# A change to a kernel

A Trainium2 kernel in raw Bass. Each change is traced through the code before it is run; then its result is given, and at the end why.

## The inputs

From the reference program:

~~~python
kernel_name = 'mk_gnn_resnorm_d1_gnn_r8_3df9fb'
_drawn_inputs = setup_inputs
def setup_inputs(seed: int=0):
    np.random.seed(seed)
    _w = jnp.asarray
    def _rec_inputs():
        import jax
        import jax.numpy as jnp
        _gk = jax.random.key(seed)
        x = -0.0006008 + 1.001 * jax.random.normal(jax.random.fold_in(_gk, 1), (6250, 128), jnp.float32)
        src = jax.random.randint(jax.random.fold_in(_gk, 2), (100000,), 0, 6250, jnp.int32)
        dst = jax.random.randint(jax.random.fold_in(_gk, 3), (100000,), 0, 6250, jnp.int32)
        _o = jnp.argsort(dst, stable=True)
        src = src[_o]
        dst = dst[_o]
        edge_attr_128 = 0.000167468 + 1.0002 * jax.random.normal(jax.random.fold_in(_gk, 11), (100000, 128), jnp.float32)
        return (x, src, dst, edge_attr_128)
    x, src, dst, edge_attr_128 = _rec_inputs()
    def _L0_gnn_setup():
        import jax, jax.numpy as jnp
        import numpy as np
        N_NODES = 2500
        N_EDGES = 40000
        D = 128
        LN_EPS = 1e-05
        key = jax.random.key(seed)
        k1, k2, k3, k4 = jax.random.split(key, 4)
        x = jax.random.normal(k1, (N_NODES, D), dtype=jnp.float32)
        edge_index = jax.random.randint(k2, (2, N_EDGES), 0, N_NODES, dtype=jnp.int64)
        edge_attr = jax.random.normal(k3, (N_EDGES, D), dtype=jnp.float32)
        W = jax.random.normal(k4, (3 * D, D), dtype=jnp.float32) / np.sqrt(3 * D)
        b = jnp.zeros((D,), dtype=jnp.float32)
        gamma = jnp.ones((D,), dtype=jnp.float32)
        beta = jnp.zeros((D,), dtype=jnp.float32)
        return {'x': x, 'edge_index': edge_index, 'edge_attr': edge_attr, 'W': W, 'b': b, 'gamma': gamma, 'beta': beta}
    _L0_gnn_all = _L0_gnn_setup()
    _L0_gnn_in = {k: v for k, v in _L0_gnn_all.items() if k in ('W', 'b', 'gamma', 'beta')}
    del _L0_gnn_all
    return {'x': x, 'src': src, 'dst': dst, 'edge_attr_128': edge_attr_128, 'L0_gnn_W': _L0_gnn_in['W'], 'L0_gnn_b': _L0_gnn_in['b'], 'L0_gnn_gamma': _L0_gnn_in['gamma'], 'L0_gnn_beta': _L0_gnn_in['beta']}
def setup_inputs(seed=0):
    import zlib
    import numpy as np
    out = dict(_drawn_inputs(seed))
    spreads = {'L0_gnn_b': (0.0, 0.1), 'L0_gnn_gamma': (1.0, 0.2), 'L0_gnn_beta': (0.0, 0.1)}
    factors = {}
    for name, (base, spread) in spreads.items():
        noise = np.random.default_rng([zlib.crc32(name.encode()), seed]).standard_normal(out[name].shape)
        drawn = base * np.exp(spread * noise) if base else spread * noise
        out[name] = jnp.asarray(drawn.astype(out[name].dtype))
    for name, factor in factors.items():
        out[name] = (out[name] * factor).astype(out[name].dtype)
    return out
~~~

## The kernel

This version passes the check below. Parts that the changes do not touch are left out, as marked.

~~~python
import concourse.bass as bass
from concourse import mybir
from contextlib import ExitStack
F32 = mybir.dt.float32
BF16 = mybir.dt.bfloat16
I32 = mybir.dt.int32
ALU = mybir.AluOpType
ACT = mybir.ActivationFunctionType
AX = mybir.AxisListType
P = 128
D = 128
LN_EPS = 1e-5
COLS = 8
# ... lines 14 to 16 left out
RING = 4
UNIT = 256
UJ = UNIT // P
SJ = 2 * UJ
AHEAD = 3
LEAD = 26
HS_RING = 8
FETCH = 4
# ... lines 25 to 31 left out
def bass_gnn_resnorm(nc, x, src, dst, edge, W, b, gamma, beta, out):
# ... lines 33 to 39 left out
    BK = NB + 1
# ... lines 41 to 49 left out
    PAIRS = 4
    LOOPED = -(-(FUSED + FETCH) // PAIRS) * PAIRS
# ... lines 52 to 59 left out
    assert (FUSED + FETCH) % 2 == 0 and FIRST_FULL - 1 + STEPS <= NG and C % DC == 0 and DU * DV >= BK
    tabB = nc.dram_tensor("tabB", (NB * P, 3 * D), BF16)
    near = nc.dram_tensor("near", (NG, GE), BF16)
    rows = nc.dram_tensor("rows", (E + BK * UNIT + 2 * GE, ROW), F32)
# ... lines 64 to 71 left out
    with ctx:
        def sb(name, shape, dt=F32):
            return ctx.enter_context(nc.sbuf_tensor(name, shape, dt))
        def sem(name):
            return ctx.enter_context(nc.semaphore(name))
        def sems(name, n):
            return [sem(f"{name}{i}") for i in range(n)]
        bank = [ctx.enter_context(nc.psum_tensor(f"bank{i}", [P, 512], F32)) for i in range(8)]
        iota_row = sb("iota_row", [P, P])
        iota_col = sb("iota_col", [P, 1])
        iota_list = sb("iota_list", [P, NLIST])
        iota_blk = sb("iota_blk", [P, BK], BF16)
        ident = sb("ident", [P, P])
        ident_bf = sb("ident_bf", [P, P], BF16)
        before = sb("before", [P, P], BF16)
        not_before = sb("not_before", [P, P], BF16)
        pick = sb("pick", [P, 2 * NR - 1], BF16)
        ones_f = sb("ones_f", [P, P])
# ... lines 90 to 117 left out
        cnt = sb("cnt", [NR, BK])
        cum = sb("cum", [NR, BK])
        room_of = sb("room_of", [P, BK])
        r_ent = sb("r_ent", [P, 4])
        end_at = sb("end_at", [P, BK])
        start = sb("start", [P, BK])
        pad_at = sb("pad_at", [P, BK])
        pad_i = sb("pad_i", [1, BK], I32)
        full_i = sb("full_i", [1, BK], I32)
# ... lines 127 to 132 left out
        x_in = sb("x_in", [P, NB, D])
# ... lines 134 to 136 left out
        SUMS, TABA, HS, PRE = NB * ROW, NB * 3 * D // 2, HS_RING // 2 * SJ * ROW, 2 * SJ * D
        room = sb("room", [P, BK * C // 2])
        onehot = room[:].bitcast(BF16).rearrange("p (b c) -> p b c", b=BK)
# ... lines 140 to 142 left out
        hs_low = [hs_room[:, k * SJ * ROW:(k + 1) * SJ * ROW].rearrange("p (j c) -> p j c", j=SJ) for k in range(HS_RING // 2)]
        pre_room = room[:, SUMS + TABA + HS:SUMS + TABA + HS + PRE]
        pre = [pre_room[:, k * SJ * D:(k + 1) * SJ * D].rearrange("p (j d) -> p j d", j=SJ) for k in range(2)]
        selT_room = room[:, SUMS + TABA + HS + PRE:SUMS + TABA + HS + PRE + 512].bitcast(BF16)
        selT = [selT_room[:, k * SJ * P:(k + 1) * SJ * P] for k in range(2)]
        assert SUMS + TABA + HS + PRE + 512 <= BK * C // 2
# ... lines 149 to 153 left out
        fl_i = small[0:NR, 2 * NB:2 * NB + 2 * BK].bitcast(I32).rearrange("p (v b) -> p v b", v=2)
        at0 = 2 * NB + 2 * BK
# ... lines 156 to 161 left out
        reached = small[:, at1:at1 + 4 * BK].rearrange("p (c b) -> p c b", c=4)
        at2 = at1 + 4 * BK
        only = small[:, at2:at2 + 4 * NB].rearrange("p (c b) -> p c b", c=4)
# ... lines 165 to 193 left out
        y2 = p1[:, 0:NB * D].rearrange("p (t d) -> p t d", t=NB)
        near_bc = sb("near_bc", [P, RING, GE], BF16)
        turn = sb("turn", [P, 2 * HALF + GE + RING * COLS * BK // 2])
        eT = [turn[:, h * HALF:(h + 1) * HALF] for h in range(2)]
        hot_dT = [turn[:, 2 * HALF + h * HALF:2 * HALF + (h + 1) * HALF].bitcast(BF16) for h in range(2)]
        hot_room = turn[:, 2 * HALF + GE:2 * HALF + GE + RING * COLS * BK // 2].bitcast(BF16)
        hot = [hot_room[:, k * COLS * BK:(k + 1) * COLS * BK].rearrange("p (j b) -> p j b", j=COLS) for k in range(RING)]
# ... lines 201 to 203 left out
        prod = sb("prod", [P, COLS, BK])
# ... lines 205 to 207 left out
        late = sb("late", [P, NB * P])
        xT = late
        sel = [late[:, k * SJ * P:(k + 1) * SJ * P].rearrange("p (j n) -> p j n", j=SJ) for k in range(RING)]
        sel_top = [late[:, k * SJ * P:(k + 1) * SJ * P].bitcast(BF16).rearrange("p (j n h) -> p j n h", j=SJ, h=2)[:, :, :, 1] for k in range(RING)]
        MSG = RING * SJ * P
        msg_room = late[:, MSG:MSG + 2 * SJ * ROW].rearrange("p (k j c) -> p k j c", k=2, j=SJ)
        JUNK = MSG + 2 * SJ * ROW
        junk_room = late[:, JUNK:JUNK + 2 * SJ * D]
        MORE_HS = JUNK + 2 * SJ * D
        hs_high = [late[:, MORE_HS + k * SJ * ROW:MORE_HS + (k + 1) * SJ * ROW].rearrange("p (j c) -> p j c", j=SJ) for k in range(HS_RING // 2)]
        hs = hs_low + hs_high
        assert MORE_HS + HS_RING // 2 * SJ * ROW <= NB * P
        junk = [junk_room[:, k * SJ * D:(k + 1) * SJ * D].rearrange("p (j d) -> p j d", j=SJ) for k in range(2)]
        b_rows = late[:, 0:RING * COLS * 3 * D // 2].bitcast(BF16).rearrange("p (k j c) -> p k j c", k=RING, j=COLS)
        b_part = late[:, 0:RING * COLS * 3 * D // 2].bitcast(BF16).rearrange("p (k j v d) -> p k j v d", k=RING, j=COLS, v=3)
        b_whole = turn[:, 2 * HALF:2 * HALF + HALF].rearrange("p (j d) -> p j d", j=4)
        dst_i = near_bc[:].rearrange("p k e -> p (k e)").bitcast(I32)[:, 0:C]
        dst_idx = sb("dst_idx", [P, RING, COLS], I32)
        ssq = sb("ssq", [P, 2, SJ])
        std = sb("std", [P, 2, SJ])
        rstd = sb("rstd", [P, 2, SJ])
        CH = 7
        NCH = NB // CH
        ACT_CHUNKS = (2, 4)
        STD_LAG = 3
        y = sums[:, :, 0:D]
        y_small = p1[:, NB * D:NB * (D + 11)]
        ystat = y_small[:, 0:NB * 6].rearrange("p (t c) -> p t c", t=NB)
        ymv = y_small[:, NB * 6:NB * 8].rearrange("p (t c) -> p t c", t=NB)
        ystd = y_small[:, NB * 8:NB * 9]
        yrstd = y_small[:, NB * 9:NB * 10]
        yshift = y_small[:, NB * 10:NB * 11]
        E_BANK, H_BANK, T_BANK, A_BANK, O_BANK = 1, 2, 4, 5, 7
        ranks_ps = bank[0][:, 0:BK]
        turned = bank[T_BANK][:].bitcast(BF16)[:, 0:SJ * P]
        o_ps = [bank[k][:, 0:2 * ROW].rearrange("p (v c) -> p v c", v=2) for k in (O_BANK, H_BANK)]
        s_iota = sem("iotas_made")
        s_zero = sem("pool_constants_made")
        s_const = sem("dve_constants_made")
        s_idx_in = sem("src_loaded")
        s_dst_in = sem("dst_loaded")
        s_w = sem("weights_loaded")
        s_v = sem("vectors_loaded")
        s_x = sems("x_part_loaded", 6)
        s_xl = sem("x_last_loaded")
        s_dve = sem("dve_chain")
        s_wc = sem("weights_centred")
        s_bias = sem("bias_centred")
        s_idx_f = sem("indices_as_float")
        s_idx_t = sem("indices_turned")
        s_col = sem("index_columns_read")
        s_digit = sem("block_digits_made")
        s_dcnt = sem("digits_counted")
        s_spread = sem("digit_counts_spread")
        s_tot = sem("blocks_totalled")
        s_hot = sem("counting_onehot_made")
        s_cnt = sem("edges_counted")
        s_cnt_r = sem("counts_read")
        s_cum = sem("counts_summed")
        s_base = sem("starts_made")
        s_win = sem("windows_found")
        s_wbc = sem("windows_turned")
        s_wi = sem("windows_known")
        s_near = sem("window_offsets_made")
        s_near_st = sem("window_offsets_stored")
        s_xt = sem("x_turned")
        s_xc = sem("xT_copied")
        s_bm = sem("b_multiplied")
        s_bhi = sem("b_high_made")
        s_br = sem("b_rest_made")
        s_bmid = sem("b_mid_made")
        s_blo = sem("b_low_made")
        s_tab = sems("b_stored", 4)
        s_pads = sem("pads_known")
        s_fill = sem("pads_filled")
        s_l0 = sem("units_by_group_known")
        s_lt = sem("units_by_group_turned")
        s_lr = sem("unit_of_each_place_known")
        s_lb = sem("unit_of_each_place_spread")
        s_fill0 = sem("last_pad_filled")
        s_l1 = sem("list_rows_made")
        s_l2 = sem("list_rows_picked")
        s_l3 = sem("list_entries_made")
        s_l4 = sem("list_entries_turned")
# ... lines 292 to 306 left out
        hot_made = sem("block_onehot_made")
        h_done = sem("edges_multiplied")
        rank_mm = sem("ranks_summed")
        rank_read = sem("ranks_read")
        rank_sum = sem("ranks_reduced")
        pos_ready = sem("positions_made")
        lo_ready = sem("node_numbers_staged")
        st_ready = sem("rows_staged")
        st_free = sems("rows_scattered", RING)
        dst_t = sem("dst_turned")
        dsti_ready = sem("dst_indices_made")
        b_ready = sems("b_rows_gathered", RING)
        hs_ready = sems("hs_loaded", HS_RING)
        n_sel = sem("selectors_made")
        n_selT = sem("selectors_turned")
        n_selTc = sem("selT_copied")
        n_a = sem("a_rows_selected")
        n_pre = sem("pre_made")
        n_ssq = sem("squares_summed")
        n_std = sem("std_made")
        n_rs = sem("rstd_made")
        n_msg = sem("messages_made")
        n_o = sem("messages_summed")
        n_run = sem("runs_made")
        f_gain = sem("sums_times_gain")
        f_lift = sem("x_and_lift_added")
        f_eb = sem("edges_times_lift")
        f_add = sem("terms_added")
        f_st = sem("final_stats")
        f_mv = sem("final_mean_and_variance")
        f_sd = sem("final_std")
        f_sc = sem("final_scales")
        f_ya = sem("act_final_rows")
        f_yd = sem("dve_final_rows")
        f_out = sem("output_stored")
        H2 = NG // 2
        COUNTED = {4: (0, 17), 5: (17, 33), 6: (33, H2), 8: (H2, H2 + 17), 9: (H2 + 17, H2 + 33), 10: (H2 + 33, NG)}
        A_AT, LIST_AT = 11, 12
        assert A_AT + NQ <= LEAD - 1 and LIST_AT + 10 <= LEAD - FETCH
        U0 = 5
        U1 = (NG - 1) // RING - 1
        def below(n, d, lim):
            return isinstance(n, int) and n + d < lim
        def group_trips(eng, step):
            for g in range(RING * U0):
                step(g, g % RING, g // RING)
            with eng.Fori(U0, U1) as u:
                for k in range(RING):
                    step(u * RING + k, k, u)
# ... lines 356 to 372 left out
        def drain_trips(eng, n_trips, step):
            first = LOOPED // PAIRS
            for s in range(FUSED, LOOPED):
                step(s, s % HS_RING, s // HS_RING * 2, None, lambda lag: True)
            with eng.Fori(first, n_trips + (first - 1)) as i:
                for c in range(PAIRS):
                    step(i * PAIRS + c, c, i, None, lambda lag: True)
            for t in range(-PAIRS, 3):
                step((n_trips + first) * PAIRS + t, t % PAIRS, n_trips + first + t // PAIRS, None, lambda lag, t=t: t + lag < 0)
# ... lines 382 to 384 left out
        def hs_at(s, c, q, r, lag):
            if isinstance(s, int):
# ... lines 387 to 397 left out
        def o_at(s, c, lag):
            if isinstance(s, int):
# ... lines 400 to 414 left out
        def _(sp):
# ... lines 416 to 418 left out
            for i in range(6):
                sp.dma_start(x_in[:, 8 * i:8 * i + 8, :], x_v[:, 8 * i:8 * i + 8, :]).then_inc(s_x[i], 16)
            sp.wait_ge(s_zero, 1)
            sp.dma_start(x_in[0:N_LAST, NB - 1, :], x[(NB - 1) * P:N, :]).then_inc(s_xl, 16)
            def load_edges(g, k):
                last = isinstance(g, int) and g == NG - 1
# ... lines 425 to 446 left out
            def load_pair(s, c, q, r, drained=False):
                kk, _ = hs_at(s, c, q, r, FETCH)
# ... lines 449 to 452 left out
                for v in range(2):
                    sp.dma_start(hs[kk][:, v * UJ:(v + 1) * UJ, :],
                                 rows_ap[bass.ds(at[v], UNIT), :].rearrange("(p j) c -> p j c", j=UJ)).then_inc(hs_ready[kk], 16)
            with sp.If_eq(groups_without_window(sp), 0):
# ... lines 457 to 463 left out
                def step(g, k, u):
                    if not (isinstance(g, int) and g + AHEAD >= NG):
                        kk = slot(k, AHEAD)
                        if not below(g, 0, 1):
                            sp.wait_ge(e_turned, 2 * g)
                        load_edges(g + AHEAD, kk)
# ... lines 470 to 472 left out
                        load_window(g + AHEAD, kk)
                    if isinstance(g, int) and g == 1:
                        sp.wait_ge(s_pads, 1)
                        fill_pad(NB - 1)
                    if isinstance(g, int) and 1 <= g and 4 * g - 4 < NB - 1:
# ... lines 478 to 494 left out
            with sp.Else():
# ... lines 496 to 498 left out
                def step(g, k, u):
                    if not (isinstance(g, int) and g + AHEAD >= NG):
# ... lines 501 to 519 left out
            for c in range(NCH):
                lo, hi = c * CH, (c + 1) * CH
                by_act = sum(a <= c for a in ACT_CHUNKS)
                if c in ACT_CHUNKS:
# ... lines 524 to 526 left out
                if c < NCH - 1:
                    sp.dma_start(out_v[:, lo:hi, :], y2[:, lo:hi, :]).then_inc(f_out, 16)
                else:
                    sp.dma_start(out_v[:, lo:hi - 1, :], y2[:, lo:hi - 1, :]).then_inc(f_out, 16)
                    sp.dma_start(out[(NB - 1) * P:N, :], y2[0:N_LAST, hi - 1, :]).then_inc(f_out, 16)
            sp.wait_ge(f_out, 16 * (NCH + 1))
        @block.gpsimd
        def _(pool):
            nc.gpsimd.iota(iota_row[:], [[1, P]], base=0, channel_multiplier=0,
# ... lines 536 to 538 left out
            nc.gpsimd.memset(x_in[:, NB - 1, :], 0.0).then_inc(s_zero, 1)
            nc.gpsimd.memset(ones_f[:], 1.0).then_inc(s_iota, 1)
# ... lines 541 to 543 left out
            nc.gpsimd.iota(iota_blk[:], [[1, BK]], base=0, channel_multiplier=0,
# ... lines 545 to 568 left out
            with pool.Else():
# ... lines 570 to 580 left out
                def step(g, k, u):
                    if not (isinstance(g, int) and g + 2 >= NG):
# ... lines 583 to 588 left out
            for c in range(NCH):
                yc = y[:, c * CH:(c + 1) * CH, :]
                nc.gpsimd.tensor_tensor(yc, yc, gain[:].unsqueeze(1).to_broadcast([P, CH, D]), ALU.mult).then_inc(f_gain, 1)
        @block.tensor
        def _(pe):
            pe.wait_ge(s_const, 1)
            pe.wait_ge(s_iota, 11)
            def turn_indices(v, banks):
                for j in range(COLS):
                    o = bank[banks[j // 4]][:, 0:4 * NG].rearrange("p (j g) -> p j g", j=4)
                    mm = pe.transpose(o[:, j % 4, :], idx_f[:, v, j // 4 * HALF + j % 4:(j // 4 + 1) * HALF:4], ident[0:NG, 0:NG])
# ... lines 600 to 602 left out
            def x_turn(q):
# ... lines 604 to 610 left out
                for t in range(n):
                    mm = pe.transpose(bank[4 + q % 2][:, t * P:(t + 1) * P], x_in[:, 4 * q + t, :], ident[:])
# ... lines 613 to 629 left out
            def count_groups(lo, hi):
                pe.wait_ge(s_hot, 1 if hi <= NG // 2 else 2)
                pe.wait_ge(s_br, NQ)
                for g in range(lo, hi):
                    mm = pe.matmul(bank[O_BANK][0:NR, 0:BK * COLS], pick[:, NR - 1 - g:2 * NR - 1 - g],
                                   onehot[:, :, g * COLS:(g + 1) * COLS], start=(g == 0), stop=(g == NG - 1))
                if hi == NG:
                    mm.then_inc(s_cnt, 1)
            def sum_counts():
                pe.wait_ge(s_cnt_r, 1)
                pe.matmul(bank[T_BANK][0:NR, 0:BK], upto[0:NR, 0:NR], cnt[:], start=True, stop=True).then_inc(s_cum, 1)
            x_turn(0)
            for q in range(NQ):
                if q + 1 < NQ:
                    x_turn(q + 1)
                if q == 0:
                    pe.wait_ge(s_wc, 1)
                b_mult(q)
                if q == 6:
                    count_digits()
                if q == 8:
                    pe.wait_ge(s_spread, 1)
                    pe.matmul(bank[3][:, 0:DU * DV], ones_f[0:DM, :], spread.rearrange("p u v -> p (u v)"), start=True, stop=True).then_inc(s_tot, 1)
                    pe.wait_ge(s_win, 1)
                    pe.matmul(bank[2][:, 0:2 * NG + 2], ones_f[0:NG, :], w_diag[:], start=True, stop=True).then_inc(s_wbc, 1)
            pe.wait_ge(s_base, 1)
            pe.wait_ge(s_wi, 1)
            pe.matmul(ranks_ps, ones_f[0:1, :], start[0:1, :], start=True, stop=False, skip_group_check=True)
            def ranks(g, k):
                pe.wait_ge(hot_made, g + 1)
                if not below(g, 0, 1):
                    pe.wait_ge(rank_read, g)
                    for j in range(COLS):
                        pe.matmul(ranks_ps, not_before[:], hot[slot(k, -1)][:, j, :], start=False, stop=False, skip_group_check=True)
                for j in range(COLS):
                    mm = pe.matmul(ranks_ps, before[:], hot[k][:, j, :], start=False, stop=(j == COLS - 1), skip_group_check=True)
                mm.then_inc(rank_mm, 1)
            def turn_edges(g, k, u, h):
                if h == 0:
                    pe.wait_ge(e_ready[k], u * 16 + 16)
                if not below(2 * g + h, 0, 1):
                    pe.wait_ge(eT_ready, 2 * g + h)
                for t in range(4):
                    j = 4 * h + t
                    mm = pe.transpose(bank[E_BANK][:, t * P:(t + 1) * P], e_sb[:, k, j * D:(j + 1) * D], ident[:])
                mm.then_inc(e_turned, 1)
            def a_mult(q):
                n = min(4, NB - 4 * q)
                if q == 0:
                    pe.wait_ge(s_bias, 1)
                if q >= 2:
                    pe.wait_ge(s_ar, q - 1)
                for t in range(n):
                    pe.matmul(bank[A_BANK + q % 2][:, t * D:(t + 1) * D], xT[:, (4 * q + t) * P:(4 * q + t + 1) * P], wc[:, 0, :],
                              start=(t == 0), stop=False, skip_group_check=True)
                for t in range(n):
                    mm = pe.matmul(bank[A_BANK + q % 2][:, t * D:(t + 1) * D], ones_f[0:1, :], bc[0:1, :], start=False, stop=(t == n - 1),
                                   skip_group_check=True)
                mm.then_inc(s_am, 1)
            def turn_units():
                pe.wait_ge(s_l0, 1)
                pe.matmul(bank[T_BANK][0:1, 0:NR], t_now, ident[0:NR, 0:NR], start=True, stop=True).then_inc(s_lt, 1)
            def spread_places():
                pe.wait_ge(s_lr, 1)
                pe.matmul(bank[T_BANK][:, 0:NLIST], ones_f[0:1, :], r_row, start=True, stop=True)
                for c in range(4):
                    mm = pe.matmul(bank[O_BANK][:, c:c + 1], r_row[:, c * P:(c + 1) * P], ones_f[0:1, 0:1], start=True, stop=True)
# ... lines 697 to 702 left out
            def turn_entries():
                pe.wait_ge(s_l3, 1)
                for v in range(2):
                    for c in range(4):
                        mm = pe.matmul(bank[(T_BANK, O_BANK)[v]][0:1, c * P:(c + 1) * P], ent[:, v, c:c + 1], ident[:], start=True, stop=True)
                mm.then_inc(s_l4, 1)
            regs = [pe.alloc_register(f"pe_blk{v}") for v in range(2)]
            def sum_tile(s, c, jj, drained=False):
                kk, o = slot(c, -2), o_ps[o_at(s, c, -2) if drained else 0]
                if jj == 0:
                    pe.wait_ge(n_msg, s - 1)
                    lag = 3 if drained and not (isinstance(s, int) and s < FUSED + 2) else 2
                    if not below(s, -2, 1):
                        pe.wait_ge(n_run, 2 * (s - lag))
                mm = pe.matmul(o[:, jj // UJ, :], sel[kk][:, jj, :], msg_room[:, kk % 2, jj, :],
                               start=(jj % UJ == 0), stop=(jj % UJ == UJ - 1))
                if jj == SJ - 1:
                    mm.then_inc(n_o, 1)
            def sum_pair(s, c, drained=False):
                for jj in range(SJ):
                    sum_tile(s, c, jj, drained)
            def turn_selectors(s, c):
# ... lines 725 to 727 left out
                for j in range(SJ):
                    mm = pe.transpose(turned[:, j * P:(j + 1) * P], sel_top[slot(c, 1)][:, j, :], ident_bf[:])
                mm.then_inc(n_selT, 1)
            def select_tile(s, c, at, jj):
# ... lines 732 to 736 left out
                for part in range(3):
                    mm = pe.matmul(bank[A_BANK + b2][:, jj * D:(jj + 1) * D], selT[b2][:, jj * P:(jj + 1) * P],
                                   tabA[:, bass.ds(at[jj // UJ], 1), part, :], start=(part == 0), stop=(part == 2))
                if jj == SJ - 1:
                    mm.then_inc(n_a, 1)
            def select_a(s, c, at):
                for jj in range(SJ):
                    select_tile(s, c, at, jj)
            with pe.If_eq(groups_without_window(pe), 0):
                def edge_tile(g, k, h, t):
                    if t == 0:
                        pe.wait_ge(eT_ready, 2 * g + h + 1)
                        if not below(g, 0, 1):
                            pe.wait_ge(st_ready, 2 * g + h - 1)
                    o = bank[H_BANK + h][:, t * D:(t + 1) * D]
                    pe.matmul(o, eT[h][:, t * P:(t + 1) * P], wc[:, 2, :], start=(t == 0), stop=False, skip_group_check=True)
                    if h == 0 and t == 0:
                        pe.wait_ge(hdt_made, g + 1)
                        pe.wait_ge(w_ready[k], g // RING * 32 + 32)
                    pick_t = hot_dT[k % 2][0:WR, (4 * h + t) * P:(4 * h + t + 1) * P]
                    mm = pe.matmul(o, pick_t, win[0:WR, k, h, :], start=False, stop=(t == 3), skip_group_check=True)
                    if t == 3:
                        mm.then_inc(h_done, 1)
                ranks(0, 0)
                def step(g, k, u):
                    for h in range(2):
                        s, c, q, r = pair_of(g, h)
                        if not below(s, 1, 0):
                            if below(s, 0, 0):
                                pe.wait_ge(s_list, 1)
                                pe.wait_ge(s_alo, NQ)
                            at = entry(pe, regs, blk_i, s + 1, NB - 1)
                        summing, selecting = not below(s, -2, 0), not below(s, 1, 0)
                        turn_edges(g, k, u, h)
                        if summing:
                            sum_tile(s, c, 0)
                            sum_tile(s, c, 1)
                        if selecting:
                            turn_selectors(s, c)
                        if h == 0 and not (isinstance(g, int) and g == NG - 1):
                            ranks(g + 1, slot(k, 1))
                        edge_tile(g, k, h, 0)
                        if summing:
                            sum_tile(s, c, 2)
                        edge_tile(g, k, h, 1)
                        if summing:
# ... lines 783 to 787 left out
                        if selecting:
                            for jj in range(1, SJ):
# ... lines 790 to 796 left out
                            turn_units()
                        if t == LIST_AT + 5:
                            spread_places()
                        if t == LIST_AT + 7:
                            pick_rows()
                        if t == LIST_AT + 9:
                            turn_entries()
                        if A_AT <= t < A_AT + NQ:
                            a_mult(t - A_AT)
                every_group(step)
            with pe.Else():
                pe.wait_ge(s_idx_f, 2)
                pe.wait_ge(s_col, 1)
                turn_indices(1, (2, 3)).then_inc(dst_t, 1)
                count_groups(0, NG // 2)
                count_groups(NG // 2, NG)
                sum_counts()
                turn_units()
                spread_places()
                pick_rows()
                turn_entries()
                for q in range(NQ):
                    a_mult(q)
                ranks(0, 0)
                def step(g, k, u):
                    for h in range(2):
                        turn_edges(g, k, u, h)
                        if h == 0 and not (isinstance(g, int) and g == NG - 1):
                            ranks(g + 1, slot(k, 1))
                        pe.wait_ge(eT_ready, 2 * g + h + 1)
                        if below(g, 0, 1):
                            pe.wait_ge(dsti_ready, 1)
                        else:
                            pe.wait_ge(st_ready, 2 * g + h - 1)
                        for t in range(4):
                            mm = pe.matmul(bank[H_BANK + h][:, t * D:(t + 1) * D], eT[h][:, t * P:(t + 1) * P], wc[:, 2, :],
                                           start=True, stop=True)
                        mm.then_inc(h_done, 1)
                group_trips(pe, step)
                def step(s, c, q, r, on):
                    if on(1):
                        at = entry(pe, regs, blk_i, s + 1, NB - 1)
                    if on(-2):
                        sum_pair(s, c)
                    if on(1):
                        turn_selectors(s, c)
                        select_a(s, c, at)
                pe.wait_ge(s_list, 1)
                pair_trips(pe, step)
            pe.wait_ge(st_ready, 2 * NG)
            def step(s, c, q, r, on):
                if on(1):
                    at = entry(pe, regs, blk_i, s + 1, NB - 1)
                    turn_selectors(s, c)
                if on(-2):
                    sum_pair(s, c, True)
                if on(1):
                    select_a(s, c, at)
            drain_trips(pe, trip_count(pe), step)
        @block.scalar
        def _(act):
            act.dma_start(w_sb, W.rearrange("(t p) d -> p t d", p=P)).then_inc(s_w, 16)
            act.dma_start(vecs[:, 1, :], gamma.partition_broadcast(P)).then_inc(s_v, 16)
            act.dma_start(vecs[:, 0, :], b.partition_broadcast(P)).then_inc(s_v, 16)
            act.dma_start(vecs[:, 2, :], beta.partition_broadcast(P)).then_inc(s_v, 16)
            act.dma_start(idx_rows[0:NG - 2, 1, :], dst[0:(NG - 2) * GE].rearrange("(g e) -> g e", e=GE)).then_inc(s_dst_in, 16)
            act.dma_start(idx_rows[NG - 2:NG - 1, 1, :], dst[(NG - 2) * GE:(NG - 1) * GE].rearrange("(g e) -> g e", g=1)).then_inc(s_dst_in, 16)
            act.dma_start(idx_rows[NG - 1:NG, 1, :], dst[E - GE:E].rearrange("(g e) -> g e", g=1)).then_inc(s_dst_in, 16)
            def x_copy(q):
                n = min(4, NB - 4 * q)
                act.wait_ge(s_xt, q + 1)
                nc.scalar.copy(xT[:, 4 * q * P:(4 * q + n) * P], bank[4 + q % 2][:, 0:n * P]).then_inc(s_xc, 1)
            def b_high(q):
                n = min(4, NB - 4 * q)
                act.wait_ge(s_bm, q + 1)
                if q >= 4:
                    act.wait_ge(s_tab[q % 4], 16 * (q // 4))
                nc.scalar.copy(b_st[:, q % 4, 0:n, 0, :], bank[6 + q % 2][:, 0:n * D].rearrange("p (t d) -> p t d", t=n)).then_inc(s_bhi, 1)
            def b_mid(q):
                n = min(4, NB - 4 * q)
                act.wait_ge(s_br, q + 1)
                nc.scalar.copy(b_st[:, q % 4, 0:n, 1, :], b_left[:, q % 2, 0:n, :]).then_inc(s_bmid, 1)
# ... lines 879 to 914 left out
            def squares(s, c):
# ... lines 916 to 919 left out
                for j in range(SJ):
# ... lines 921 to 975 left out
            for c in range(NCH + STD_LAG):
                if c < NCH:
                    for t in range(c * CH, (c + 1) * CH):
                        a = nc.scalar.activation(y2[:, t, :], lift[:], ACT.Copy, scale=sums[:, t, D:ROW])
                    a.then_inc(f_eb, 1)
                d = c - STD_LAG
                if d >= 0:
                    act.wait_ge(f_mv, d + 1)
                    lo, hi = d * CH, (d + 1) * CH
                    nc.scalar.activation(ystd[:, lo:hi], ymv[:, lo:hi, 1], ACT.Sqrt, bias=eps[:]).then_inc(f_sd, 1)
                if d - 1 in ACT_CHUNKS:
                    act.wait_ge(f_sc, d)
                    for t in range((d - 1) * CH, d * CH):
                        a = nc.scalar.activation(y2[:, t, :], y[:, t, :], ACT.Identity, bias=yshift[:, t:t + 1],
# ... lines 990 to 992 left out
        def _(dve):
# ... lines 994 to 999 left out
            nc.vector.tensor_scalar(ident[:], iota_row[:], iota_col[:], None, ALU.is_equal).then_inc(s_const, 1)
            nc.vector.tensor_scalar(ident_bf[:], iota_row[:], iota_col[:], None, ALU.is_equal)
            nc.vector.tensor_scalar(before[:], iota_row[:], iota_col[:], None, ALU.is_gt)
            nc.vector.tensor_scalar(not_before[:], iota_row[:], iota_col[:], None, ALU.is_le)
            nc.vector.tensor_scalar(upto, iota_row[:], iota_col[:], None, ALU.is_ge)
# ... lines 1005 to 1012 left out
            nc.vector.tensor_reduce(same_col, ident[0:DM, 0:DM].rearrange("p (u c) -> p c u", c=DC), AX.X, ALU.add)
            link(nc.vector.tensor_reduce(same_u[:, 0:DU], ident[0:DM, 0:DM].rearrange("p (u c) -> p u c", c=DC), AX.X, ALU.add))
# ... lines 1015 to 1018 left out
            link(nc.vector.tensor_tensor(wc[:], w_sb, w_mean[:].unsqueeze(2).to_broadcast([P, 3, D]), ALU.subtract))
# ... lines 1020 to 1022 left out
            nc.vector.tensor_tensor(wc[:], wc[:], sgn[:].unsqueeze(1).to_broadcast([P, 3, D]), ALU.mult).then_inc(s_wc, 1)
# ... lines 1024 to 1054 left out
            def repeats(lo, hi):
                for d in range(1, COLS):
                    m = COLS - d
                    eq = same[:, 0:(hi - lo) * m].rearrange("p (g j) -> p g j", j=m)
                    link(nc.vector.tensor_tensor(eq, hv[:, lo:hi, d:COLS], hv[:, lo:hi, 0:m], ALU.is_equal))
                    link(nc.vector.tensor_tensor(dv[:, lo:hi, d:COLS], dv[:, lo:hi, d:COLS], eq, ALU.add))
# ... lines 1061 to 1081 left out
            for h in range(2):
                nc.vector.tensor_scalar(w_diag[:, h * NG:(h + 1) * NG], ident[0:NG, 0:NG], w_low[:, h:h + 1], 3.0, ALU.mult, ALU.mult)
# ... lines 1084 to 1094 left out
            link(nc.vector.memset(dup[:], 0.0))
            repeats(0, 14)
            b_step(7)
            dve.wait_ge(s_dcnt, 1)
            link(nc.vector.tensor_tensor(diagonal, bank[1][0:DM, 0:DV * DC].rearrange("p (v c) -> p v c", v=DV),
                                         same_col.unsqueeze(1).to_broadcast([DM, DV, DC]), ALU.mult))
            link(nc.vector.tensor_reduce(col_counts, diagonal, AX.X, ALU.add))
            nc.vector.tensor_tensor(spread, u_step.unsqueeze(2).to_broadcast([DM, DU, DV]),
                                    col_counts.unsqueeze(1).to_broadcast([DM, DU, DV]), ALU.mult).then_inc(s_spread, 1)
            b_step(8)
            b_step(9)
            dve.wait_ge(s_tot, 1)
            link(nc.vector.tensor_scalar(room_of[:], bank[3][:, 0:BK], float(UNIT), None, ALU.add))
            link(nc.vector.tensor_tensor_scan(end_at[:], room_of[:], room_of[:], 0.0, ALU.add, ALU.bypass))
            nc.vector.tensor_tensor(start[:], end_at[:], room_of[:], ALU.subtract).then_inc(s_base, 1)
            nc.vector.tensor_scalar(pad_i[:], end_at[0:1, :], float(-UNIT), None, ALU.add).then_inc(s_pads, 1)
            dve.wait_ge(s_wbc, 1)
            link(nc.vector.tensor_copy(w_i[:], bank[2][0:1, 0:2 * NG + 1]))
            nc.vector.tensor_tensor(w_i[0:1, 2 * NG:2 * NG + 1], w_i[0:1, 2 * NG:2 * NG + 1], bank[2][0:1, 2 * NG + 1:2 * NG + 2], ALU.add).then_inc(s_wi, 1)
            b_step(10)
            def block_onehot(g, k):
                if not below(g, 0, RING):
                    dve.wait_ge(rank_mm, g - 2)
                nc.vector.tensor_tensor(hot[k], iota_blk[:].unsqueeze(1).to_broadcast([P, COLS, BK]),
                                        hi_bf[:, bass.ds(g * COLS, COLS)].unsqueeze(2).to_broadcast([P, COLS, BK]),
                                        ALU.is_equal).then_inc(hot_made, 1)
            block_onehot(0, 0)
            b_step(11)
            block_onehot(1, 1)
            b_step(12)
            b_step(13)
            def final_vectors():
                link(nc.vector.tensor_tensor(gain[:], gb, sgn[:], ALU.mult))
                link(nc.vector.tensor_scalar(floor[:], gain[:], GAIN_MIN, None, ALU.max))
                link(nc.vector.reciprocal(floor[:], floor[:]))
                link(nc.vector.scalar_tensor_tensor(floor[:], beta_bc, -(float(D) ** -0.5), floor[:], ALU.mult, ALU.mult))
                link(nc.vector.tensor_scalar(floor[:], floor[:], -U_MAX, U_MAX, ALU.max, ALU.min))
                link(nc.vector.tensor_scalar(gain[:], gain[:], float(D) ** 0.5, None, ALU.mult))
                nc.vector.scalar_tensor_tensor(lift[:], gain[:], -U_MAX, beta_bc, ALU.mult, ALU.max)
            def count_onehot(h, lo, hi):
                half = slice(h * C // 2, (h + 1) * C // 2)
                for bk in range(lo, hi):
                    a = nc.vector.tensor_scalar(onehot[:, bk, half], hi_bf[:, half], float(bk), None, ALU.is_equal)
                if hi == BK:
                    a.then_inc(s_hot, 1)
            def read_counts():
                dve.wait_ge(s_cnt, 1)
                nc.vector.tensor_reduce(cnt[:], bank[O_BANK][0:NR, 0:BK * COLS].rearrange("p (b j) -> p b j", j=COLS),
                                        AX.X, ALU.add).then_inc(s_cnt_r, 1)
            def list_rows():
                dve.wait_ge(s_cum, 1)
                link(nc.vector.tensor_copy(cum[:], bank[T_BANK][0:NR, 0:BK]))
# ... lines 1147 to 1158 left out
            def list_places():
# ... lines 1160 to 1167 left out
                link(nc.vector.tensor_tensor(units, by_four, behind[:, 0:STEPS].unsqueeze(2).to_broadcast([1, STEPS, 4]), ALU.add))
                link(nc.vector.tensor_tensor(too_far, units, done_by.unsqueeze(2).to_broadcast([1, STEPS, 4]), ALU.is_ge))
# ... lines 1170 to 1184 left out
            def list_entries():
                nc.vector.tensor_scalar(pad_at[:], end_at[:], float(-UNIT), None, ALU.add)
                nc.vector.memset(reached[:, :, NB:BK], 0.0)
                dve.wait_ge(s_l2, 1)
                picked = bank[T_BANK][:, 0:8 * NB].rearrange("p (c v b) -> p c v b", c=4, v=2)
                link(nc.vector.tensor_tensor(reached[:, :, 0:NB], picked[:, :, 0, :], r_ent[:].unsqueeze(2).to_broadcast([P, 4, NB]), ALU.is_le))
                link(nc.vector.tensor_reduce(ent[:, 0, :], reached[:, :, 0:NB], AX.X, ALU.add))
                nc.vector.tensor_scalar(ent[:, 0, :], ent[:, 0, :], -1.0, None, ALU.add)
                link(nc.vector.tensor_tensor(only, reached[:, :, 0:NB], reached[:, :, 1:BK], ALU.subtract))
# ... lines 1194 to 1218 left out
            def rank_products(g, k):
# ... lines 1220 to 1222 left out
                nc.vector.tensor_tensor(prod[:], hot[k], ranks_ps.unsqueeze(1).to_broadcast([P, COLS, BK]), ALU.mult).then_inc(rank_read, 1)
# ... lines 1224 to 1241 left out
            def add_pair(s, c, q, r):
                b2, kk = c % 2, hs_at(s, c, q, r, 0)[0]
# ... lines 1244 to 1246 left out
                    dve.wait_ge(n_msg, s - 1)
                nc.vector.tensor_tensor(pre[b2], bank[A_BANK + b2][:].rearrange("p (j d) -> p j d", j=SJ),
                                        hs[kk][:, :, 0:D], ALU.add).then_inc(n_pre, 1)
            def root_inverse(s, c):
                b2 = (c - 1) % 2
                dve.wait_ge(n_std, s)
                if not below(s, -1, 2):
                    dve.wait_ge(n_msg, s - 2)
                nc.vector.reciprocal(rstd[:, b2, :], std[:, b2, :]).then_inc(n_rs, 1)
            def messages(s, c):
                b2 = (c - 1) % 2
                dve.wait_ge(n_rs, s)
                if not below(s, -1, 2):
                    dve.wait_ge(n_o, s - 2)
                for j in range(SJ):
                    a = nc.vector.scalar_tensor_tensor(msg_room[:, b2, j, 0:D], pre[b2][:, j, :], rstd[:, b2, j:j + 1],
                                                       floor[:], ALU.mult, ALU.max)
                a.then_inc(n_msg, 1)
            def selectors(s, c, q, r):
                kk, hk = slot(c, 2), hs_at(s, c, q, r, 2)
                dve.wait_ge(hs_ready[hk[0]], hk[1] * 32)
                if not below(s, 2, RING):
                    dve.wait_ge(n_o, s + 3 - RING)
                nc.vector.tensor_tensor(sel[kk], iota_row[:].unsqueeze(1).to_broadcast([P, SJ, P]),
                                        hs[hk[0]][:, :, D].unsqueeze(2).to_broadcast([P, SJ, P]), ALU.is_equal).then_inc(n_sel, 1)
            after_setup = chain[0]
            dve.wait_ge(s_wi, 1)
            with dve.If_eq(groups_without_window(dve), 0):
                def dst_selectors(g, k, u):
                    dve.wait_ge(n_ready[k], u * 16 + 16)
                    if not below(g, 0, 2):
                        dve.wait_ge(h_done, 2 * g - 2)
                    nc.vector.tensor_scalar(hot_dT[k % 2], near_bc[:, k, :], third[:], None, ALU.is_equal).then_inc(hdt_made, 1)
                dst_selectors(0, 0, 0)
                rank_products(0, 0)
                rank_sums(0)
                positions(0, 0, 0)
                def step(g, k, u):
                    last = isinstance(g, int) and g == NG - 1
                    k1, u1 = slot(k, 1), u + (k + 1) // RING
                    for h in range(2):
                        s, c, q, r = pair_of(g, h)
                        if not below(s, -3, 0):
                            at = entry(dve, regs, blk_i, s - 3, NB - 1)
                            add_run(s, c, at, 0)
                        if not below(s, -1, 0):
                            root_inverse(s, c)
                        if not below(s, -3, 0):
                            add_run(s, c, at, 1)
# ... lines 1296 to 1320 left out
                    if g < 4:
                        count_onehot(g // 2, g % 2 * BK // 2, BK // 2 if g % 2 == 0 else BK)
# ... lines 1323 to 1340 left out
            with dve.Else():
# ... lines 1342 to 1355 left out
                for h in range(2):
                    count_onehot(h, 0, BK)
# ... lines 1358 to 1372 left out
                def step(g, k, u):
                    last = isinstance(g, int) and g == NG - 1
                    k1, u1 = slot(k, 1), u + (k + 1) // RING
                    if not (isinstance(g, int) and g + 2 >= NG):
# ... lines 1377 to 1381 left out
                    if not (isinstance(g, int) and g + 2 >= NG):
                        kk = (k + 2) % RING
                        if not below(g, 2, RING):
                            dve.wait_ge(b_ready[kk], (u + (k + 2) // RING) * 16 * COLS)
                        dst_numbers(g + 2, kk)
# ... lines 1387 to 1414 left out
                    if on(0):
                        add_pair(s, c, q, r)
                    if on(2):
                        selectors(s, c, q, r)
                pair_trips(dve, step)
            def step(s, c, q, r, on):
                if on(-3):
                    at = entry(dve, regs, blk_i, s - 3, NB - 1)
                if on(0):
                    add_pair(s, c, q, r)
                if on(-3):
                    add_run(s, c, at, 0, True)
                if on(-1):
                    root_inverse(s, c)
                if on(-3):
                    add_run(s, c, at, 1, True)
                if on(-1):
                    messages(s, c)
                if on(2):
                    selectors(s, c, q, r)
            drain_trips(dve, trip_count(dve), step)
            for c in range(NCH + 1):
                if c < NCH:
                    yc, y2c = y[:, c * CH:(c + 1) * CH, :], y2[:, c * CH:(c + 1) * CH, :]
                    dve.wait_ge(f_eb, c + 1)
                    nc.vector.tensor_tensor(y2c, y2c, x_in[:, c * CH:(c + 1) * CH, :], ALU.add).then_inc(f_lift, 1)
                    dve.wait_ge(f_lift, c + 1)
                    dve.wait_ge(f_gain, c + 1)
                    nc.vector.tensor_tensor(yc, yc, y2c, ALU.add).then_inc(f_add, 1)
                    dve.wait_ge(f_add, c + 1)
                    for t in range(c * CH, (c + 1) * CH):
                        a = nc.vector.bn_stats(ystat[:, t, :], y[:, t, :])
                    a.then_inc(f_st, 1)
                    dve.wait_ge(f_st, c + 1)
                    for t in range(c * CH, (c + 1) * CH):
                        a = nc.vector.bn_aggr(ymv[:, t, :], ystat[:, t, :])
                    a.then_inc(f_mv, 1)
                if c > 0:
                    lo, hi = (c - 1) * CH, c * CH
                    dve.wait_ge(f_sd, c)
                    link(nc.vector.reciprocal(yrstd[:, lo:hi], ystd[:, lo:hi]))
                    nc.vector.scalar_tensor_tensor(yshift[:, lo:hi], ymv[:, lo:hi, 0], -1.0, yrstd[:, lo:hi],
                                                   ALU.mult, ALU.mult).then_inc(f_sc, 1)
                    if c - 1 not in ACT_CHUNKS:
                        for t in range(lo, hi):
                            a = nc.vector.tensor_scalar(y2[:, t, :], y[:, t, :], ymv[:, t, 0:1], yrstd[:, t:t + 1],
                                                        ALU.subtract, ALU.mult)
                        a.then_inc(f_yd, 1)
_INS = ['x', 'src', 'dst', 'edge_attr_128', 'L0_gnn_W', 'L0_gnn_b', 'L0_gnn_gamma', 'L0_gnn_beta']
_OUTS = [((6250, 128), 'float32')]
def kernel(**inputs):
    import numpy as _np
    import concourse.bacc as _bacc
# ... lines 1468 to 1475 left out
    for i, (shape, dtype) in enumerate(_OUTS):
# ... lines 1477 to 1482 left out
~~~

## The check

Each version is built for the chip and then run in the instruction-level simulator with its race detector on. The run must end, and the outputs must be finite and agree with the reference within bounds. A version can fail by a data race, a semaphore race, a deadlock, NaN or inf, wrong values, a read of memory that it has not written, or a refusal by the build. The simulator fills memory that was never written with NaN and refuses most reads of bytes that still belong to an earlier tile. The race detector takes semaphore waits and drains, with what follows from them, as order. Queue order serves between TensorE's matmuls and transposes, except in the row-tile case below; on another engine it does not order a compute instruction's write after an earlier compute instruction's read, whatever the distance. It also counts as data races, when nothing orders them, two engines on one PSUM bank and 32-partition quadrant, reads included; two matmuls from different row tiles of one tiling mode into one bank and quadrant; and two Pool instructions in which different Q7 cores both read or both write the same 16 partitions, the cores being counted from each operand's start partition. A wait on an engine's compute instruction covers its earlier compute instructions. Most reads of SBUF or PSUM bytes last written under another tensor's name are refused, padding included.

## Change 1, to the kernel above

~~~diff
--- before.py
+++ after.py
@@ -239,6 +239,7 @@
         yshift = y_small[:, NB * 10:NB * 11]
         E_BANK, H_BANK, T_BANK, A_BANK, O_BANK = 1, 2, 4, 5, 7
         ranks_ps = bank[0][:, 0:BK]
+        iota_ps = bank[0][:, 128:128 + P]
         turned = bank[T_BANK][:].bitcast(BF16)[:, 0:SJ * P]
         o_ps = [bank[k][:, 0:2 * ROW].rearrange("p (v c) -> p v c", v=2) for k in (O_BANK, H_BANK)]
         s_iota = sem("iotas_made")
@@ -265,6 +266,8 @@
         s_cnt_r = sem("counts_read")
         s_cum = sem("counts_summed")
         s_base = sem("starts_made")
+        s_begun = sem("ranks_begun")
+        s_iota_ps = sem("iota_in_psum")
         s_win = sem("windows_found")
         s_wbc = sem("windows_turned")
         s_wi = sem("windows_known")
@@ -654,7 +657,7 @@
                     pe.matmul(bank[2][:, 0:2 * NG + 2], ones_f[0:NG, :], w_diag[:], start=True, stop=True).then_inc(s_wbc, 1)
             pe.wait_ge(s_base, 1)
             pe.wait_ge(s_wi, 1)
-            pe.matmul(ranks_ps, ones_f[0:1, :], start[0:1, :], start=True, stop=False, skip_group_check=True)
+            pe.matmul(ranks_ps, ones_f[0:1, :], start[0:1, :], start=True, stop=False, skip_group_check=True).then_inc(s_begun, 1)
             def ranks(g, k):
                 pe.wait_ge(hot_made, g + 1)
                 if not below(g, 0, 1):
@@ -757,6 +760,7 @@
                     mm = pe.matmul(o, pick_t, win[0:WR, k, h, :], start=False, stop=(t == 3), skip_group_check=True)
                     if t == 3:
                         mm.then_inc(h_done, 1)
+                pe.wait_ge(s_iota_ps, 1)
                 ranks(0, 0)
                 def step(g, k, u):
                     for h in range(2):
@@ -817,6 +821,7 @@
                 turn_entries()
                 for q in range(NQ):
                     a_mult(q)
+                pe.wait_ge(s_iota_ps, 1)
                 ranks(0, 0)
                 def step(g, k, u):
                     for h in range(2):
@@ -1115,7 +1120,8 @@
             def block_onehot(g, k):
                 if not below(g, 0, RING):
                     dve.wait_ge(rank_mm, g - 2)
-                nc.vector.tensor_tensor(hot[k], iota_blk[:].unsqueeze(1).to_broadcast([P, COLS, BK]),
+                numbers = iota_blk[:] if isinstance(g, int) and g < 2 else iota_ps[:, 0:BK]
+                nc.vector.tensor_tensor(hot[k], numbers.unsqueeze(1).to_broadcast([P, COLS, BK]),
                                         hi_bf[:, bass.ds(g * COLS, COLS)].unsqueeze(2).to_broadcast([P, COLS, BK]),
                                         ALU.is_equal).then_inc(hot_made, 1)
             block_onehot(0, 0)
@@ -1267,9 +1273,12 @@
                 dve.wait_ge(hs_ready[hk[0]], hk[1] * 32)
                 if not below(s, 2, RING):
                     dve.wait_ge(n_o, s + 3 - RING)
-                nc.vector.tensor_tensor(sel[kk], iota_row[:].unsqueeze(1).to_broadcast([P, SJ, P]),
+                nc.vector.tensor_tensor(sel[kk], iota_ps.unsqueeze(1).to_broadcast([P, SJ, P]),
                                         hs[hk[0]][:, :, D].unsqueeze(2).to_broadcast([P, SJ, P]), ALU.is_equal).then_inc(n_sel, 1)
             after_setup = chain[0]
+            dve.wait_ge(s_begun, 1)
+            nc.vector.tensor_copy(iota_ps, iota_row[:]).then_inc(s_iota_ps, 1)
+            dve.wait_ge(s_iota_ps, 1)
             dve.wait_ge(s_wi, 1)
             with dve.If_eq(groups_without_window(dve), 0):
                 def dst_selectors(g, k, u):
~~~

### Trace

1. The diff, hunk by hunk.
- `iota_ps = bank[0][:, 128:128 + P]` names columns 128 to 255 of PSUM bank 0. `ranks_ps` is columns 0 to BK-1 of that bank.
- Two semaphores, `s_begun` and `s_iota_ps`, are added.
- The opening `ranks_ps` matmul increments `s_begun`.
- TensorE waits for `s_iota_ps` before `ranks(0, 0)`, in both branches.
- `block_onehot(g, k)` reads `iota_ps[:, 0:BK]` for every g except the Python integers 0 and 1.
- `selectors` reads `iota_ps` in place of `iota_row`.
- VectorE waits for `s_begun`, copies `iota_row` into `iota_ps`, increments `s_iota_ps` and waits on it.

2. Sizes. There are 6250 nodes in blocks of 128, so NB = 49 and BK = 50. `ranks_ps` takes columns 0 to 49 (bytes 0 to 199) and `iota_ps` takes bytes 512 to 1023. They share no bytes, and both lie inside the 2 KiB bank. Both cover 128 partitions, so they share all four quadrants of bank 0. A group is P * COLS = 1024 edges, and 100000 edges give NG = 98 groups.

3. Do the new operands suit the engine? `tensor_copy` writes fp32 to PSUM, a 4-byte dtype, which is legal. `selectors` then has one PSUM input and one SBUF input (`hs[...][:, :, D]`). `block_onehot` has `iota_ps` in PSUM and `hi_bf` in SBUF. The Trainium skill's PSUM page allows one PSUM tensor input per VectorE instruction, and each has exactly one. Integers 0 to 127 are exact in fp32, and `hi_bf` is compared as before. The values stay right.

4. Who writes `iota_ps` before its first read? The copy does, and `dve.wait_ge(s_iota_ps, 1)` follows it on VectorE. `block_onehot(0, 0)` and `block_onehot(1, 1)` are issued before the copy, and they take `iota_blk` by the `g < 2` test. All later readers stand after the copy, so no unwritten bytes are read.

5. Can later matmuls destroy the copied data? The opening matmul has `start=True`, which clears bits over the whole bank but no data, and it precedes the copy through `s_begun`. The printed `ranks` matmuls use `start=False` and write columns 0 to 49 only. Columns 128 to 255 keep their contents. The other printed users after setup are banks 1, 2, 3, 4, 5, 6 and 7 (`E_BANK`, `H_BANK + h`, `T_BANK`, `A_BANK + b2`, `O_BANK`). Nothing printed overwrites the iota.

6. Could the handshake hang? TensorE reaches the opening matmul after `s_base` and `s_wi`. VectorE gives both before `b_step(10)`, well ahead of its wait for `s_begun`. TensorE next waits for `s_iota_ps` before `ranks(0, 0)` in the windowed branch. VectorE reaches that copy without any `rank_mm` wait, because `block_onehot` 0 and 1 skip it. The cycle does not exist. In the other branch `count_groups` comes before the new wait; VectorE issues the copy before its branch, so that wait is met too.

7. Is the copy itself separate from TensorE's accesses to bank 0? `s_begun` comes from the matmul itself, so that write is complete. The next printed bank 0 write is in `ranks(0, 0)`, behind `pe.wait_ge(s_iota_ps, 1)`. That pair is ordered.

8. Now the readers in the loop. TensorE's `ranks(g, k)` has two guards:
`pe.wait_ge(hot_made, g + 1)` and, past the first group, `pe.wait_ge(rank_read, g)`.
`rank_read` is raised by `rank_products`. Before the change, that was VectorE's only bank 0 read in the loop, so the two guards were enough. Now `selectors` and `block_onehot` read bank 0 as well. What holds `ranks` away from them?

9. First trip, windowed branch. Before step 0, VectorE issues `rank_products(0, 0)`, after which `rank_read` is 1. `hot_made` is already 2. TensorE's step 0, h = 0, issues `ranks(1, 1)`, needing `hot_made` ≥ 2 and `rank_read` ≥ 1. Both are met before VectorE has done any of step 0. From then on, sixteen matmuls (eight with `not_before`, eight with `before`) write bank 0, and `rank_mm` becomes 2 at their end. VectorE's step 0 must supply `block_onehot(2, 2)`, since `ranks(2, 2)` needs `hot_made` 3. For that call `isinstance(g, int) and g < 2` is false, so it reads bank 0. Its only wait is `dve.wait_ge(rank_mm, g - 2)`, and that is skipped for g < RING = 4. Its own lines give no order against `ranks(1, 1)`.

10. A middle trip, g = 50. `ranks(51)` needs `hot_made` ≥ 52 and `rank_read` ≥ 51, both supplied by the end of VectorE's step 49. In step 50, `block_onehot(52)` waits for `rank_mm` ≥ 50, which means `ranks(49)` is complete. It says nothing of `ranks(51)`, which raises `rank_mm` to 52.

11. The pair pipeline in the same step. `selectors` waits for `hs_ready` and `n_o` ≥ s - 1 only, and neither comes from `ranks`. Each step holds two pairs, h = 0 and h = 1, so two bank 0 reads of SJ * P = 512 elements arise per group. TensorE issues `ranks(g + 1)` in h = 0 after `sum_tile` and `turn_selectors`. Its guards name neither `n_sel` nor the current pair's reads. On the printed waits, TensorE writing bank 0 and VectorE reading it can overlap.

12. Could the unseen order close this? The calls of `rank_products`, `block_onehot` and `selectors` inside VectorE's windowed step lie in lines left out. One placement would save it: `rank_products(g + 1)`, assumed to wait for `rank_mm` ≥ g + 2, ahead of both `selectors` calls, and `block_onehot(g + 2)` after both. Then `ranks(g + 2)` would be held by `hot_made`, which covers earlier VectorE reads. No changed line enforces that, and the diff moves no call. The printed `add_run` and `root_inverse` open each half, so the pair work is interleaved with the group work over both halves. A `selectors` or `block_onehot` outside that narrow interval is unordered.

13. Does a difference of columns help? The PSUM page says that a TensorE write and a VectorE read collide on the same bank and quadrant even at disjoint columns. Columns 0 to 49 against 128 to 255 therefore still count.

14. The drain. `pe.wait_ge(st_ready, 2 * NG)` comes after the last `ranks`, and nothing printed writes bank 0 there. `selectors` in the drain reads a quiet bank, so this part closes.

15. Weighing. Values, legality, initialisation and progress hold. The added handshake orders only the copy, while the repeated readers of `iota_ps` carry no wait against the `ranks` matmuls of the same period. The remaining doubt is the hidden call order of step 12. The forecast is a data race: a PSUM conflict on bank 0 between a `ranks` matmul and a VectorE read of `iota_ps`, met first in the early groups of the fused loop.

Verdict before the run: it fails with a data race (chance of passing: 13 in 100).

### Result

The version failed with a data race.

~~~text
PsumBankConflict: PSUM bank conflict (core 0): DVE READ(bank0) and the earlier PE WRITE(bank0) both use PSUM bank 0, partitions 0-31, and nothing orders them: the earlier instruction is PE instruction #186 and engine DVE is only synchronized with PE instructions through #166.
Prior Instruction I-13191 :  PE Matmult out=[dt.float32@bank0_set:[[512, 128], [1, 50]]] in=[dt.bfloat16@turn_set+4846:[[5696, 128], [1, 50]], dt.bfloat16@before_set:[[128, 128], [1, 128]]] start_tensor_calc=False stop_tensor_calc=True tile_size=(128, 128) tile_position=(0, 0)  update:S[ranks_summed]++1
Current Instruction I-38805 : DVE TensorTensor out=[dt.bfloat16@turn_set+4896:[[5696, 128], [1, 400]]] in=[dt.float32@bank0_set+128:[[512, 128], [0, 8], [1, 50]], dt.bfloat16@hi_bf_set+16:[[784, 128], [1, 8], [0, 50]]] op=AluOpType.is_equal  update:S[block_onehot_made]++1
~~~

## Trying a fix

Step 9 found it: `hi_bf_set+16` is `block_onehot(2, 2)` reading `bank0_set+128`. PE #186 is the last matmul of `ranks(1, 1)` (`turn_set+4846`), while DVE is synchronized only through #166. Steps 10 and 11 give the same gap for later groups and `selectors`.

~~~diff
--- before.py
+++ after.py
@@ -1119,6 +1119,6 @@
             b_step(10)
             def block_onehot(g, k):
-                if not below(g, 0, RING):
-                    dve.wait_ge(rank_mm, g - 2)
+                if not below(g, 0, 2):
+                    dve.wait_ge(rank_mm, g)
                 numbers = iota_blk[:] if isinstance(g, int) and g < 2 else iota_ps[:, 0:BK]
                 nc.vector.tensor_tensor(hot[k], numbers.unsqueeze(1).to_broadcast([P, COLS, BK]),
@@ -1303,4 +1303,6 @@
                         if not below(s, -3, 0):
                             add_run(s, c, at, 1)
+                        if h == 0 and not last:
+                            dve.wait_ge(rank_mm, g + 2)
                         if not below(s, -1, 0):
                             messages(s, c)
~~~

`block_onehot(g)` now follows `ranks(g - 1)`, and `hot_made` holds `ranks(g)` behind it. The step's wait puts `selectors` after `ranks(g + 1)`; `turn_selectors` likely waits on `n_sel`, holding `ranks(g + 2)`. The wait stands after both `add_run` calls, whose `n_run` counts TensorE needs to reach `ranks(g + 1)`. The risk is a deadlock if TensorE needs later VectorE work first, or a left-out order that differs. Passing is more likely. Chance of passing: 73 in 100.

The patched version passed the check.

The run confirms that both waits together remove the race without deadlock in the check; no chip run was made. `iota_ps` stays, so the fault is cured. The cause's "the same gap for later groups and `selectors`" is false for `selectors` from s = 2: its `n_o` wait already follows `ranks(g + 1)`. There the step's wait adds order not needed; neither wait was tested alone. "likely waits on `n_sel`" guesses at left-out lines, and so does "puts `selectors` after `ranks(g + 1)`", since the windowed step's `selectors` calls are not printed.

## Why change 1 failed

The deciding rule is in the Trainium skill's PSUM page: a TensorE write and a VectorE read conflict by bank and 32-partition quadrant, even at disjoint columns. Before the change `block_onehot` read `iota_blk` and `selectors` read `iota_row`, both in SBUF. A run of the failing version on a chip could go wrong: the page says the hardware does not arbitrate, and colliding reads mostly return wrong data with status 1004.

The trace in hindsight. Step 9 decided it, and step 13 supplied the bank rule. Step 11 is false from s = 2 on, and steps 12 and 15 repeat it for `selectors`. Step 12's one placement is too narrow for `block_onehot` as well: from s = 2 on, a `block_onehot(g + 2)` issued after the first `selectors` of step g follows `ranks(g + 1)` by that call's `n_o` wait. `selectors(s)` waits for `n_o` ≥ s - 1, which TensorE raises in its own half for pair s, by the last `sum_tile`, after `ranks(g + 1)`; a wait on a compute instruction covers that engine's earlier compute instructions. On the other side, `turn_selectors`, which reads what `selectors` made, stands in TensorE's queue before the next `ranks`.

Step 12 rested on the left-out call order inside the windowed step. The first result settles that doubt for `block_onehot(2, 2)`. Step 10's middle trip also leans on that order, and no run shows it.

For s < 2, where the `n_o` wait is skipped, no run shows whether `selectors` raced: the check stopped at the first pair. The patched version puts the step's `rank_mm` wait there as well, so its pass does not tell.

To carry over. When an operand read repeatedly moves into a PSUM bank that matmuls keep writing, check that every such read, not just the copy that fills it, is ordered with those matmuls by bank and quadrant; disjoint columns are no protection.
